# A change to a kernel

A Trainium2 kernel in raw Bass. Each change is traced through the code before it is run; then its result is given, and at the end why.

## The inputs

From the reference program:

~~~python
kernel_name = 'mk_xattn_seq_d2_seqx_r4_f3f353'
~~~

The reference program's inputs, by name, type and shape:

~~~text
x: float32 [8, 100, 512]
ctx_2048: float32 [8, 361, 512]
L0_xattn_w_q: float32 [512, 512]
L0_xattn_w_k: float32 [512, 512]
L0_xattn_w_v: float32 [512, 512]
L0_xattn_w_o: float32 [512, 512]
L0_xattn_alpha: float32 []
L1_xattn_ln1_scale: float32 [512]
L1_xattn_ln1_offset: float32 [512]
L1_xattn_wq1: float32 [512, 2048]
L1_xattn_bq1: float32 [2048]
L1_xattn_wk1: float32 [512, 2048]
L1_xattn_bk1: float32 [2048]
L1_xattn_wv1: float32 [512, 2048]
L1_xattn_bv1: float32 [2048]
L1_xattn_wo1: float32 [2048, 512]
L1_xattn_bo1: float32 [512]
L1_xattn_bias_k1: float32 [1, 1, 16, 128]
L1_xattn_bias_v1: float32 [1, 1, 16, 128]
L1_xattn_ln2_scale: float32 [512]
L1_xattn_ln2_offset: float32 [512]
L1_xattn_wq2: float32 [512, 2048]
L1_xattn_bq2: float32 [2048]
L1_xattn_wk2: float32 [512, 2048]
L1_xattn_bk2: float32 [2048]
L1_xattn_wv2: float32 [512, 2048]
L1_xattn_bv2: float32 [2048]
L1_xattn_wo2: float32 [2048, 512]
L1_xattn_bo2: float32 [512]
L1_xattn_bias_k2: float32 [1, 1, 16, 128]
L1_xattn_bias_v2: float32 [1, 1, 16, 128]
L1_xattn_ln_mlp_scale: float32 [512]
L1_xattn_ln_mlp_offset: float32 [512]
L1_xattn_w_fc1: float32 [512, 2048]
L1_xattn_b_fc1: float32 [2048]
L1_xattn_w_fc2: float32 [2048, 512]
L1_xattn_b_fc2: float32 [512]
~~~

## The kernel

This version passes the check below. Parts that the changes do not touch are left out, as marked.

~~~python
from contextlib import ExitStack
import numpy as np
import concourse.bass as bass
from concourse import mybir
F32 = mybir.dt.float32
F32R = mybir.dt.float32r
ACT = mybir.ActivationFunctionType
ALU = mybir.AluOpType
AX_X = mybir.AxisListType.X
P = 128
B, L, D = 8, 100, 512
S = 361
T = S + 1
H = 16
DC = D // P
HALVES = 2
TURNS = HALVES
NB = B // HALVES
N = NB * L
NQ = N // 2
# ... lines 21 to 23 left out
PAIRS = H // 2
STEPS = 2 * NB
# ... lines 26 to 31 left out
Y_BANKS = (5, 6, 3, 4, 5, 6, 7, 3)
WQ, WK, WV, WO = range(4)
SCALE_COL, OFFSET_COL, RES_COL = range(3)
def build(nc, xT_d, ctxT_d, ctx_d, l0w_d, alpha_d, pair_w_d, cols_d, rows_d, norm_d, mlp_w_d, mlp_b_d, out_d):
    with ExitStack() as ctx:
        def sb(name, shape, dt=F32, stack=ctx):
            return stack.enter_context(nc.sbuf_tensor(name, shape, dt))
        def split(name, shape, stack=ctx):
            return sb(name + "_hi", shape, F32R, stack), sb(name + "_lo", shape, F32R, stack)
        def sem(name):
            return ctx.enter_context(nc.semaphore(name))
        ident = sb("ident", [P, P])
        mean_w = sb("mean_w", [P, P])
        zero_col = sb("zero_col", [P, 1])
# ... lines 46 to 56 stand in the diff
        c_hi, c_lo = split("ctxT", [P, DC, NB * T])
        r_hi, r_lo = split("ctx_rows", [P, NB * 3, D])
        with ExitStack() as before_turns:
# ... lines 60 to 83 stand in the diff
            rstd = sb("rstd", [P, 2, NQ], F32, norm)
        with ExitStack() as mlp:
            gelu = sb("gelu", [P, 2, N], F32, mlp)
            g_hi, g_lo = split("g", [P, 2, N], mlp)
            x_next = sb("x_next", [P, DC, N], F32, mlp)
            w1_hi, w1_lo = split("w1", [P, 2, D], mlp)
            w2_hi, w2_lo = split("w2", [P, 2, D], mlp)
            y_out = sb("y_out", [P, DC, N], F32, mlp)
        u_hi, u_lo = split("u", [P, DC, 2, N])
# ... lines 93 to 104 stand in the diff
        def sems(names):
            return [sem(n) for n in names.split()]
        const_ready, const0, x_ready = sems("const_ready const0 x_ready")
        alpha_ld, cols_ld, mlp_b_ld, ct_ld, cr_clear = sems("alpha_ld cols_ld mlp_b_ld ct_ld cr_clear")
        x_ld = [sem(f"x_ld{j}") for j in range(2)]
        xn_ld = sem("xn_ld")
        cr_ld = sem("cr_ld")
        l0w_ld = [sem(f"l0w_ld{j}") for j in range(2 * DC)]
        x_hi_s, x_lo_s, ct_hi_s, ct_lo_s, cr_hi_s, cr_lo_s = sems("x_hi_s x_lo_s ct_hi_s ct_lo_s cr_hi_s cr_lo_s")
# ... lines 114 to 121 stand in the diff
        vb_ld, dv_s, dv_hi_s, dv_lo_s = sems("vb_ld dv_s dv_hi_s dv_lo_s")
        bq_ready, bk_ready, bv_ready, kcol_hi, kcol_lo = sems("bq_ready bk_ready bv_ready kcol_hi kcol_lo")
        q_mm, q_hi_s, q_lo_s, k_mm, k_hi_s, k_lo_s = sems("q_mm q_hi_s q_lo_s k_mm k_hi_s k_lo_s")
        s_mm, s_max, s_neg, s_exp, s_rcp, s_norm = sems("s_mm s_max s_neg s_exp s_rcp s_norm")
        pt_mm, pt_hi_s, pt_lo_s, pb_s, u_mm, u_hi_s, u_lo_s = sems("pt_mm pt_hi_s pt_lo_s pb_s u_mm u_hi_s u_lo_s")
        o_mm, o_hi_s, o_lo_s, y_mm, y_add = sems("o_mm o_hi_s o_lo_s y_mm y_add")
        mstage_ld = [sem(f"mstage_ld{j}") for j in range(4)]
        w1_hi_s, w2_hi_s, w1_ready, w2_ready, mlp_b_ready = sems("w1_hi_s w2_hi_s w1_ready w2_ready mlp_b_ready")
        g_mm, g_gelu, g_hi_s, g_lo_s, m_mm, m_add = sems("g_mm g_gelu g_hi_s g_lo_s m_mm m_add")
# ... lines 131 to 135 left out
        def chunk(ap, c):
            return ap[:, c * P:(c + 1) * P]
        def piece(n):
            return slice(n * NQ, (n + 1) * NQ)
        def added(half, l):
            return half * (LAYERS * PAIRS * 8) + l * (PAIRS * 8) + TURNS * DC
        def batch(b):
            return slice(b * L, (b + 1) * L)
# ... lines 144 to 244 left out
        def _(pool):
            def copy(out, in_):
                return nc.gpsimd.tensor_tensor(out, in_, zero_col[0:in_.shape[0], :].broadcast_to(tuple(in_.shape)), ALU.add)
# ... lines 248 to 255 left out
            def ctx_rows_lo(b, done):
                pool.wait_ge(cr_hi_s, done + 1)
                nc.gpsimd.tensor_tensor(r_lo[0:CH, 3 * b:3 * b + 3, :], cr_stage[0:CH, :, :],
                                        r_hi[0:CH, 3 * b:3 * b + 3, :].bitcast(F32), ALU.subtract).then_inc(cr_lo_s, 1)
            def split_one(hi, lo, slot, u, hi_s, done, pairs_before):
                copy(hi, stage[slot][:, u, :]).then_inc(hi_s, 1)
                pool.wait_ge(hi_s, pairs_before * 2 + (u + 1))
                nc.gpsimd.tensor_tensor(lo, stage[slot][:, u, :], hi.bitcast(F32), ALU.subtract).then_inc(done, 1)
# ... lines 264 to 272 left out
            with pool.Fori(0, HALVES) as half:
                with pool.Fori(0, LAYERS) as l:
# ... lines 275 to 287 left out
                    def split_wv(pair, first):
                        pool.wait_ge(stage_ld[0], (pg + pair) * 32 + 16)
                        for u in range(2):
                            wait(pool, o_mm, (pg + pair) * 2, u - 1, first)
                            split_one(wv_hi[:, u, :], wv_lo[:, u, :], 0, u, wv_hi_s, wv_done, pg + pair)
                    def split_wo(pair, u, first):
                        if u == 0:
# ... lines 295 to 313 stand in the diff
                        split_wk(pair + 1, False)
                        split_wv(pair, first)
                    split_pair(0, True, False)
                    split_pair(1, False, False)
                    with pool.Fori(2, PAIRS - 1) as pair:
# ... lines 319 to 325 stand in the diff
                    pool.wait_ge(w1_hi_s, fb + (k + 1))
                    nc.gpsimd.tensor_tensor(w1_lo[:, k % 2, :], mlp_stage[k % 4][:, 0, :],
                                            w1_hi[:, k % 2, :].bitcast(F32), ALU.subtract).then_inc(w1_ready, 1)
                def w2_low(fb, k):
                    pool.wait_ge(w2_hi_s, fb + (k + 1))
                    nc.gpsimd.tensor_tensor(w2_lo[:, k % 2, :], mlp_stage[k % 4][:, 1, :],
                                            w2_hi[:, k % 2, :].bitcast(F32), ALU.subtract).then_inc(w2_ready, 1)
# ... lines 333 to 348 left out
        def _(pe):
            def mm3(out, w_hi, w_lo, x_hi, x_lo, start=True, stop=True):
                pe.matmul(out, w_hi, x_hi, start=start, stop=False)
                pe.matmul(out, w_hi, x_lo, start=False, stop=False)
                return pe.matmul(out, w_lo, x_hi, start=False, stop=stop)
            def product(out, w_hi, w_lo, x_hi, x_lo):
                for c in range(DC):
                    mm = mm3(out, w_hi(c), w_lo(c), x_hi(c), x_lo(c), start=(c == 0), stop=(c == DC - 1))
                return mm
            def single_head():
                for j in range(2):
                    for c in range(DC):
                        pe.wait_ge(l0w_ld[j * DC + c], 32)
                        for g in range(DC):
                            mm = pe.matmul(bank[j * DC + g], chunk(l0w[2 * j][:, c, :], g), l0w[2 * j + 1][:, c, :],
                                           start=(c == 0), stop=(c == DC - 1))
                            if c == DC - 1:
                                mm.then_inc(lw_mm, 1)
                def scores0(turn, b):
                    pe.wait_ge(ct_lo_s, turn * NB + b + 1)
# ... lines 369 to 371 left out
                for turn in range(TURNS):
                    xs_hi, xs_lo = ((h_hi, h_lo), (x1_hi, x1_lo))[turn]
                    pe.wait_ge(x_lo_s, turn + 1)
                    if turn == 0:
                        pe.wait_ge(lw_lo, DC)
                    else:
                        pe.wait_ge(y_add, DC)
                    for m in range(DC):
                        product(bank[m][:, 0:N], lambda c: chunk(qk_hi[:, c, :], m), lambda c: chunk(qk_lo[:, c, :], m),
# ... lines 381 to 387 stand in the diff
                        pe.wait_ge(ls_norm, done + 1)
                        for t, (t0, rows) in enumerate(CHUNKS):
                            mm = pe.transpose(bank[6][0:rows, t * L:(t + 1) * L], prob0[0:L, t0:t0 + rows],
                                              ident[0:L, 0:L])
                        mm.then_inc(lp_mm, 1)
                        if b + 1 < NB:
# ... lines 394 to 398 left out
                        for m in range(DC):
                            for t, (_, rows) in enumerate(CHUNKS):
                                mm = mm3(bank[7][:, m * L:(m + 1) * L], chunk(r_hi[0:rows, 3 * b + t, :], m),
                                         chunk(r_lo[0:rows, 3 * b + t, :], m), p0_hi[0:rows, t, :], p0_lo[0:rows, t, :],
                                         start=(t == 0), stop=(t == 2))
                        mm.then_inc(lu_mm, 1)
                    pe.wait_ge(lu_lo, turn * NB + NB)
                    for m in range(DC):
                        product(bank[m][:, 0:N], lambda c: chunk(vo_hi[:, c, :], m), lambda c: chunk(vo_lo[:, c, :], m),
                                lambda c: h_hi[:, c, :], lambda c: h_lo[:, c, :]).then_inc(ld_mm, 1)
            def norm_sums(k2, between=None):
                for n in range(2):
                    for c in range(DC):
                        mm = pe.matmul(bank[5 + n][:, 0:NQ], mean_w[:, :], xT[:, c, piece(n)], start=(c == 0),
                                       stop=(c == DC - 1))
                    mm.then_inc(n_mean, 1)
                if between is not None:
                    between()
                for n in range(2):
                    pe.wait_ge(n_sq, k2 + n + 1)
                    for c in range(DC):
                        mm = pe.matmul(bank[3 + n][:, 0:NQ], mean_w[:, :], sq[:, n, c, :], start=(c == 0),
                                       stop=(c == DC - 1))
                    mm.then_inc(n_var, 1)
            def layer(half, l):
# ... lines 424 to 437 left out
                pe.wait_ge(n_lo, half * 6 + l * 2 + 2)
                pe.wait_ge(cr_lo_s, ctx_parts(half))
                def queries(pair2, u, r):
                    pe.wait_ge(wq_done, pair2 + (u + 1))
                    product(bank[R_BANK + r][:, 0:N], lambda c: chunk(wq_hi[:, u, :], c), lambda c: chunk(wq_lo[:, u, :], c),
                            lambda c: h_hi[:, c, :], lambda c: h_lo[:, c, :]).then_inc(q_mm, 1)
                def prob_rows(st, i, first):
                    pe.wait_ge(s_norm, st + (i + 1))
                    wait(pe, pt_lo_s, st, i, first)
                    for t, (t0, rows) in enumerate(CHUNKS):
                        mm = pe.transpose(bank[PT_BANK][0:rows, t * L:(t + 1) * L], prob[0:L, t0:t0 + rows],
                                          ident[0:L, 0:L])
                    mm.then_inc(pt_mm, 1)
                def attend(st, b, first, added_before=None):
                    pe.wait_ge(pt_lo_s, st + (2 * b + 2))
                    if added_before is not None:
                        pe.wait_ge(y_add, added_before)
                    for m in range(DC):
                        if m % 2 == 0:
                            wait(pe, u_lo_s, st, 2 * b - 1 + m // 2, first)
                        out = bank[U_BANK + m // 2][:, (m % 2) * 2 * L:(m % 2 + 1) * 2 * L]
                        for t, (_, rows) in enumerate(CHUNKS):
                            mm = mm3(out, chunk(r_hi[0:rows, 3 * b + t, :], m), chunk(r_lo[0:rows, 3 * b + t, :], m),
# ... lines 461 to 478 stand in the diff
                    for m in range(DC):
                        y = u * DC + m
                        if st is not None and y in (2, 3, 7):
                            pe.wait_ge(u_lo_s, st + {2: 1, 3: 2, 7: 3}[y])
# ... lines 483 to 489 stand in the diff
                    st = pg * STEPS
                    ya = added(half, l) + (pair - 1) * 8
                    for i in range(STEPS):
                        if not (first and i < 2):
                            keys(pair, i, first)
                        if i == 0:
                            if not first:
                                attend((pg - 1) * STEPS, 2, False, ya)
                            queries(pg * 2, 0, 1)
                        if i == 1:
                            queries(pg * 2, 1, 0)
# ... lines 501 to 507 stand in the diff
                            project(pg, ya, 0, st)
                        if i == 7 and not first:
                            project(pg, ya, 1, st)
# ... lines 511 to 516 left out
                def scores_at(pg, i, first):
# ... lines 518 to 523 left out
                    mm3(bank[S_BANK][0:L, 0:T], q_hi[:, u, batch(b)], q_lo[:, u, batch(b)],
                        k_hi[:, u, :], k_lo[:, u, :]).then_inc(s_mm, 1)
                ends_apart(pe, PAIRS, pair_steps)
                end = ph * PAIRS + (PAIRS - 1)
                ya = added(half, l) + (PAIRS - 1) * 8
# ... lines 529 to 537 stand in the diff
                pe.wait_ge(x_ready, x_is(half, LAYERS))
                norm_sums(half * 6 + 4)
                pe.wait_ge(n_lo, half * 6 + 6)
                def hidden(fb, u, first):
                    pe.wait_ge(w1_ready, fb + (u + 1))
                    wait(pe, g_gelu, fb, u - 1, first)
                    product(bank[u % 2][:, 0:N], lambda c: chunk(w1_hi[:, u % 2, :], c),
# ... lines 545 to 565 left out
        def _(act):
            def copy(out, in_):
                return nc.scalar.activation(out, in_, ACT.Copy)
            def split_ctx_hi(b, done):
                act.wait_ge(ct_ld, done * 16 + 16)
                copy(c_hi[:, :, b * T + 1:(b + 1) * T], ct_stage[:, :, :]).then_inc(ct_hi_s, 1)
                act.wait_ge(cr_ld, done * 48 + 48)
                copy(r_hi[0:CH, 3 * b:3 * b + 3, :], cr_stage[0:CH, :, :]).then_inc(cr_hi_s, 1)
            def single_head():
# ... lines 575 to 578 left out
                def weights_hi(j):
                    for g in range(j * DC, j * DC + DC):
                        act.wait_ge(lw_mm, g + 1)
                        copy((qk_hi, vo_hi)[j][:, g % DC, :], bank[g]).then_inc(lw_hi, 1)
                def queries_hi(turn):
                    for m in range(DC):
                        act.wait_ge(lq_mm, turn * DC + m + 1)
                        copy(q2_hi[:, m, :], bank[m][:, 0:N]).then_inc(lq_hi, 1)
                def exp0(turn, b):
                    act.wait_ge(ls_neg, turn * NB + b + 1)
# ... lines 589 to 591 left out
                def batches(turn, between):
                    exp0(turn, 0)
                    for b in range(NB):
                        act.wait_ge(lp_mm, turn * NB + b + 1)
                        copy(p0_hi[0:CH, :, :].rearrange("p t q -> p (t q)"), bank[6][0:CH, 0:3 * L]).then_inc(lp_hi, 1)
                        if b + 1 < NB:
                            exp0(turn, b + 1)
                        act.wait_ge(lu_mm, turn * NB + b + 1)
                        copy(h_hi[:, :, batch(b)], bank[7][:, 0:DC * L].rearrange("p (m q) -> p m q", q=L))\
                            .then_inc(lu_hi, 1)
                        between(b)
                act.wait_ge(x_ld[0], 16)
                copy(h_hi[:, :, :], xT[:, :, :]).then_inc(x_hi_s, 1)
                split_ctx_hi(0, 0)
                split_ctx_hi(1, 1)
                weights_hi(0)
# ... lines 608 to 620 stand in the diff
                after_squares()
                for n in range(2):
# ... lines 623 to 632 stand in the diff
                    pg = ph * PAIRS + pair
                    st = pg * STEPS
                    u = i % 2
                    act.wait_ge(k_mm, st + (i + 1))
                    if i == 0:
                        act.wait_ge(bk_ready, pg + 1)
# ... lines 639 to 645 stand in the diff
                    act.wait_ge(s_neg, st + (i + 1))
                    wait(act, pt_mm, st, i, first)
                    stat = stats[0:L, i % 2, :]
                    nc.scalar.activation(prob[0:L, :], bank[S_BANK][0:L, 0:T], ACT.Exp, bias=stat[:, 1:2],
                                         scale=HEAD_SCALE, accum_out=stat[:, 2:3]).then_inc(s_exp, 1)
                def prob_hi(pg, i, first):
                    b, u = divmod(i, 2)
                    act.wait_ge(pt_mm, pg * STEPS + (i + 1))
                    if u == 0:
                        wait(act, pb_s, pg * NB, b, first)
                    copy(pT_hi[0:CH, :, u, :], bank[PT_BANK][0:CH, 0:3 * L].rearrange("p (t q) -> p t q", q=L))\
                        .then_inc(pt_hi_s, 1)
                def attended_hi(st, b):
                    for a in range(2):
                        act.wait_ge(u_mm, st + (2 * b + a + 1))
                        copy(u_hi[:, 2 * a:2 * a + 2, :, batch(b)],
                             bank[U_BANK + a][:, 0:4 * L].rearrange("p (m u q) -> p m u q", u=2, q=L)).then_inc(u_hi_s, 1)
                def outputs_hi(pg, u):
# ... lines 664 to 672 stand in the diff
                    if u == 0:
                        act.wait_ge(bq_ready, pg + 1)
                    nc.scalar.activation(q_hi[:, u, :], bank[R_BANK + r][:, 0:N], ACT.Identity,
                                         bias=bq_c[:, u:u + 1]).then_inc(q_hi_s, 1)
                def pair_steps(pair, first, last):
                    pg = ph * PAIRS + pair
# ... lines 679 to 704 left out
                end = ph * PAIRS + (PAIRS - 1)
# ... lines 706 to 712 left out
            def mlp_block(half):
                def w1_high(quad, k, first):
                    act.wait_ge(mstage_ld[k % 4], half * (QUADS * 16) + (quad + k // 4) * 16 + 16)
                    wait(act, g_mm, half * FB + quad * 4, k - 1, first)
                    copy(w1_hi[:, k % 2, :], mlp_stage[k % 4][:, 0, :]).then_inc(w1_hi_s, 1)
                def w2_high(quad, k, first):
                    act.wait_ge(mstage_ld[k % 4], half * (QUADS * 16) + (quad + k // 4) * 16 + 16)
                    wait(act, m_mm, (half * FB + quad * 4) * DC, (k - 1) * DC, first)
                    copy(w2_hi[:, k % 2, :], mlp_stage[k % 4][:, 1, :]).then_inc(w2_hi_s, 1)
                def first_weights():
# ... lines 723 to 729 stand in the diff
                    for u in range(4):
                        act.wait_ge(g_mm, fb + (u + 1))
                        act.wait_ge(mlp_b_ready, fb + (u + 1))
                        wait(act, g_lo_s, fb, u - 1, first)
                        nc.scalar.activation(gelu[:, u % 2, :], bank[u % 2][:, 0:N], ACT.Gelu,
                                             bias=mlp_b_c[:, u % 2:u % 2 + 1])\
# ... lines 736 to 738 left out
                        copy(g_hi[:, u % 2, :], gelu[:, u % 2, :]).then_inc(g_hi_s, 1)
# ... lines 740 to 743 left out
                        b = {(True, False, 1): 1, (False, True, 0): 2, (False, True, 2): 3}.get((first, last, u))
                        if b is not None:
                            split_ctx_hi(b, half * NB + (TURNS * NB + b))
# ... lines 747 to 753 stand in the diff
                mlp_block(half)
        @block.vector
        def _(dve):
            sub = ALU.subtract
            def low(out, value, hi):
                return nc.vector.tensor_tensor(out, value, hi.bitcast(F32), sub)
            def low_biased(out, value, bias, hi):
                return nc.vector.scalar_tensor_tensor(out=out, in0=value, scalar=bias, in1=hi.bitcast(F32), op0=ALU.add,
                                                      op1=sub)
            def block_done():
                nc.vector.memset(flag[:, :], 0.0).then_inc(x_ready, 1)
            def maxima(st, scores, scale, mm, max_s, neg_s, count):
                dve.wait_ge(mm, count)
                nc.vector.reduce_max(st[:, 0:1], scores, AX_X).then_inc(max_s, 1)
                dve.wait_ge(max_s, count)
                nc.vector.tensor_scalar(st[:, 1:2], st[:, 0:1], -scale, None, ALU.mult).then_inc(neg_s, 1)
            def normalise(st, p, exp_s, rcp_s, norm_s, count):
                dve.wait_ge(exp_s, count)
                nc.vector.reciprocal(st[:, 3:4], st[:, 2:3]).then_inc(rcp_s, 1)
                dve.wait_ge(rcp_s, count)
                nc.vector.tensor_scalar(p, p, st[:, 3:4], None, ALU.mult).then_inc(norm_s, 1)
            def split_ctx_lo(b, done):
                dve.wait_ge(ct_hi_s, done + 1)
                ctx_b = slice(b * T + 1, (b + 1) * T)
# ... lines 778 to 784 stand in the diff
                        low((qk_lo, vo_lo)[j][:, g % DC, :], bank[g], (qk_hi, vo_hi)[j][:, g % DC, :]).then_inc(lw_lo, 1)
                def queries_lo(turn):
                    for m in range(DC):
                        dve.wait_ge(lq_hi, turn * DC + m + 1)
                        low(q2_lo[:, m, :], bank[m][:, 0:N], q2_hi[:, m, :]).then_inc(lq_lo, 1)
# ... lines 790 to 794 left out
                def batches(turn, between):
                    softmax0(turn, 0)
                    for b in range(NB):
                        dve.wait_ge(lp_hi, turn * NB + b + 1)
                        low(p0_lo[0:CH, :, :].rearrange("p t q -> p (t q)"), bank[6][0:CH, 0:3 * L],
                            p0_hi[0:CH, :, :].rearrange("p t q -> p (t q)")).then_inc(lp_lo, 1)
                        if b + 1 < NB:
                            softmax0(turn, b + 1)
                        dve.wait_ge(lu_hi, turn * NB + b + 1)
                        low(h_lo[:, :, batch(b)], bank[7][:, 0:DC * L].rearrange("p (m q) -> p m q", q=L),
                            h_hi[:, :, batch(b)]).then_inc(lu_lo, 1)
                        between(b)
                def residual(turn, x):
                    for m in range(DC):
                        dve.wait_ge(ld_mm, turn * DC + m + 1)
                        nc.vector.scalar_tensor_tensor(out=xT[:, m, :], in0=bank[m][:, 0:N], scalar=alpha_col[:, 0:1],
                                                       in1=x[:, m, :], op0=ALU.mult, op1=ALU.add).then_inc(y_add, 1)
                dve.wait_ge(x_hi_s, 1)
                low(h_lo[:, :, :], xT[:, :, :], h_hi[:, :, :]).then_inc(x_lo_s, 1)
                split_ctx_lo(0, 0)
                split_ctx_lo(1, 1)
# ... lines 816 to 830 stand in the diff
                block_done()
            def norm_dve(k2, norms, between):
                for n in range(2):
# ... lines 834 to 861 stand in the diff
                    src = cols[:, kind, bass.ds(l * H + (pair * 2 + u), n)]
                    return nc.vector.tensor_scalar(out, src, 0.0, None, ALU.add).then_inc(ready, 1)
                def keys_lo(pair, i):
                    pg = ph * PAIRS + pair
# ... lines 866 to 869 left out
                    if i < 2:
                        column(k_hi[:, u, 0:1], BIAS_K, pair, kcol_hi, 1, u)
                        dve.wait_ge(kcol_hi, pg * 2 + (u + 1))
                        low(k_lo[:, u, 0:1], cols[:, BIAS_K, bass.ds(l * H + (pair * 2 + u), 1)], k_hi[:, u, 0:1])\
                            .then_inc(kcol_lo, 1)
# ... lines 875 to 880 stand in the diff
                def prob_lo(pg, i):
                    b, u = divmod(i, 2)
                    dve.wait_ge(pt_hi_s, pg * STEPS + (i + 1))
                    low(pT_lo[0:CH, :, u, :], bank[PT_BANK][0:CH, 0:3 * L].rearrange("p (t q) -> p t q", q=L),
# ... lines 885 to 892 stand in the diff
                        low(u_lo[:, 2 * a:2 * a + 2, :, batch(b)],
                            bank[U_BANK + a][:, 0:4 * L].rearrange("p (m u q) -> p m u q", u=2, q=L),
# ... lines 895 to 904 stand in the diff
                def pair_steps(pair, first, last):
                    pg = ph * PAIRS + pair
                    st = pg * STEPS
                    for i in range(STEPS):
# ... lines 909 to 921 left out
                        if i == 2:
                            if not last:
                                dve.wait_ge(q_lo_s, pg * 2 + 2)
# ... lines 925 to 930 stand in the diff
                            outputs_lo(pg, 0)
                        if i == 4 or i == 6:
                            attended_lo(st, i // 2 - 2)
                        if i == 5 and not first:
                            add_pieces(pg, 0)
                            outputs_lo(pg, 1)
# ... lines 937 to 946 left out
                def first_keys():
                    dve.wait_ge(bk_ready, ph * PAIRS + 1)
# ... lines 949 to 953 left out
                ends_apart(dve, PAIRS, pair_steps)
                end = ph * PAIRS + (PAIRS - 1)
                attended_lo(end * STEPS, 2)
# ... lines 957 to 969 stand in the diff
                nc.vector.memset(cr_stage[:, :, :], 0.0).then_inc(cr_clear, 1)
                norm_dve(half * 6 + 4, half * 3 + 2, lambda: None)
                def bias(f, u):
                    nc.vector.tensor_scalar(mlp_b_c[:, u % 2:u % 2 + 1], mlp_b[:, bass.ds(f, 1)], 0.0, None, ALU.add)\
                      .then_inc(mlp_b_ready, 1)
                def gate_lo(fb, u):
                    dve.wait_ge(g_hi_s, fb + (u + 1))
                    low(g_lo[:, u % 2, :], gelu[:, u % 2, :], g_hi[:, u % 2, :]).then_inc(g_lo_s, 1)
                def mlp_dve(quad, first, last):
                    fb = half * FB + quad * 4
                    for u in range(4):
# ... lines 981 to 986 left out
                        for m in range(DC):
                            dve.wait_ge(m_mm, fb * DC + (u * DC + m + 1))
                            nc.vector.tensor_tensor((y_out if last and u == 3 else xT)[:, m, :], bank[2 + m][:, 0:N],
                                                    xT[:, m, :], ALU.add).then_inc(m_add, 1)
                        b = {(True, False, 1): 1, (False, True, 0): 2, (False, True, 2): 3}.get((first, last, u))
                        if b is not None:
                            split_ctx_lo(b, half * NB + (TURNS * NB + b))
                bias(0, 0)
                bias(1, 1)
                split_ctx_lo(0, half * NB + TURNS * NB)
                gate_lo(half * FB, 0)
                ends_apart(dve, QUADS, mlp_dve)
# ... lines 999 to 1004 stand in the diff
            dve.wait_ge(mlp_b_ld, 16)
            with dve.Fori(0, HALVES) as half:
# ... lines 1007 to 1053 left out
~~~

## The check

Each version is built for the chip and then run in the instruction-level simulator with its race detector on. The run must end, and the outputs must be finite and agree with the reference within bounds. A version can fail by a data race, a semaphore race, a deadlock, NaN or inf, wrong values, a read of memory that it has not written, or a refusal by the build. The simulator fills memory that was never written with NaN and refuses most reads of bytes that still belong to an earlier tile. The race detector takes semaphore waits and drains, with what follows from them, as order. Queue order serves between TensorE's matmuls and transposes, except in the row-tile case below; on another engine it does not order a compute instruction's write after an earlier compute instruction's read, whatever the distance. It also counts as data races, when nothing orders them, two engines on one PSUM bank and 32-partition quadrant, reads included; two matmuls from different row tiles of one tiling mode into one bank and quadrant; and two Pool instructions in which different Q7 cores both read or both write the same 16 partitions, the cores being counted from each operand's start partition. A wait on an engine's compute instruction covers its earlier compute instructions. Most reads of SBUF or PSUM bytes last written under another tensor's name are refused, padding included.

## Change 1, to the kernel above

~~~diff
--- before.py
+++ after.py
@@ -46,11 +46,14 @@
         eps_col = sb("eps_col", [P, 1])
         alpha_col = sb("alpha_col", [P, 1])
         flag = sb("flag", [P, 1])
+        unused = sb("unused", [P, 1])
         stats = sb("stats", [P, 2, 4])
         norm_p = sb("norm_p", [P, DC, 3])
         cols = sb("cols", [P, 4, LAYERS * H])
         bq_c, bk_c, bv_c = (sb(n, [P, 2]) for n in ("bq_c", "bk_c", "bv_c"))
         mlp_b = sb("mlp_b", [P, FB])
+        dv3 = sb("dv3", [65, 2 * P], F32R)
+        pb3 = sb("pb3", [65, 2, N], F32R)
         mlp_b_c = sb("mlp_b_c", [P, 2])
         xT = sb("xT", [P, DC, N])
         h_hi, h_lo = split("h", [P, DC, N])
@@ -60,24 +63,24 @@
             l0w = [sb(f"l0w{j}", [P, DC, D], F32, before_turns) for j in range(4)]
         with ExitStack() as second_turn:
             x1 = sb("x1", [P, DC, N], F32, second_turn)
+            prob0 = sb("prob0", [P, T], F32, second_turn)
+            p0_hi, p0_lo = split("p0", [P, 3, L], second_turn)
             x1_hi, x1_lo = split("x1", [P, DC, N], second_turn)
         with ExitStack() as first_block:
             sb("l0w_space", [P, 4 * DC * D], F32, first_block)
             qk_hi, qk_lo = split("w_qk", [P, DC, D], first_block)
             vo_hi, vo_lo = split("w_vo", [P, DC, D], first_block)
             q2_hi, q2_lo = split("q2", [P, DC, N], first_block)
-            prob0 = sb("prob0", [P, T], F32, first_block)
-            p0_hi, p0_lo = split("p0", [P, 3, L], first_block)
             ct_stage = sb("ct_stage", [P, DC, S], F32, first_block)
             cr_stage = sb("cr_stage", [P, 3, D], F32, first_block)
         with ExitStack() as mlp_only:
             more_stages = [sb(f"stage{j}", [P, 2, D], F32, mlp_only) for j in (2, 3)]
         wv_hi, wv_lo = split("wv", [P, 2, D])
+        wo_hi, wo_lo = split("wo", [P, D])
         stage = [sb(f"stage{j}", [P, 2, D]) for j in range(2)]
         mlp_stage = stage + more_stages
         wq_hi, wq_lo = split("wq", [P, 2, D])
         wk_hi, wk_lo = split("wk", [P, 2, D])
-        wo_hi, wo_lo = split("wo", [P, D])
         with ExitStack() as norm:
             cen = sb("cen", [P, 2, DC, NQ], F32, norm)
             sq = sb("sq", [P, 2, DC, NQ], F32, norm)
@@ -93,12 +96,10 @@
         pT_hi, pT_lo = split("pT", [P, 3, 2, L])
         prob = sb("prob", [P, T])
         q_hi, q_lo = split("q", [P, 2, N])
-        o_hi, o_lo = split("o", [P, N])
+        dv = sb("dv", [1, 2 * P])
         k_hi, k_lo = split("k", [P, 2, T])
-        pb_hi, pb_lo = split("pb", [1, 2, N])
+        o_hi, o_lo = split("o", [P, 2, N])
         vb_rows = sb("vb_rows", [1, 2, 2 * P])
-        dv = sb("dv", [1, 2 * P])
-        dv_hi, dv_lo = split("dvs", [1, 2 * P])
         psum = ctx.enter_context(nc.psum_tensor("psum", [P, 8, 512], F32))
         bank = [psum[:, j, :] for j in range(8)]
         K_BANK, S_BANK, PT_BANK, U_BANK, R_BANK = 0, 1, 2, 3, 5
@@ -114,8 +115,8 @@
         lw_mm, lw_hi, lw_lo, lq_mm, lq_hi, lq_lo = sems("lw_mm lw_hi lw_lo lq_mm lq_hi lq_lo")
         ls_mm, ls_max, ls_neg, ls_exp, ls_rcp, ls_norm = sems("ls_mm ls_max ls_neg ls_exp ls_rcp ls_norm")
         lp_mm, lp_hi, lp_lo, lu_mm, lu_hi, lu_lo, ld_mm = sems("lp_mm lp_hi lp_lo lu_mm lu_hi lu_lo ld_mm")
-        norm_ld, n_mean, n_cen, n_sq, n_var, n_sd, n_rstd, n_scaled, n_full, n_hi, n_lo, n_res = sems(
-            "norm_ld n_mean n_cen n_sq n_var n_sd n_rstd n_scaled n_full n_hi n_lo n_res")
+        norm_ld, n_mean, n_cen, n_sq, n_var, n_sd, n_rstd, n_scaled, n_by_scale, n_hi, n_lo, n_res = sems(
+            "norm_ld n_mean n_cen n_sq n_var n_sd n_rstd n_scaled n_by_scale n_hi n_lo n_res")
         stage_ld = [sem(f"stage_ld{j}") for j in range(2)]
         wq_hi_s, wk_hi_s, wv_hi_s, wo_hi_s = sems("wq_hi_s wk_hi_s wv_hi_s wo_hi_s")
         wq_done, wk_done, wv_done, wo_done = sems("wq_done wk_done wv_done wo_done")
@@ -295,19 +296,9 @@
                             pool.wait_ge(stage_ld[0], (pg + pair) * 32 + 32)
                         wait(pool, y_mm, (pg + pair) * 8, 4 * u, first)
                         split_one(wo_hi[:, :], wo_lo[:, :], 0, u, wo_hi_s, wo_done, pg + pair)
-                    def bias_rows(pair):
-                        pool.wait_ge(vb_ld, (pg + pair) * 16 + 16)
-                        nc.gpsimd.tensor_tensor(dv[:, :], vb_rows[:, 1, :], vb_rows[:, 0, :], ALU.subtract)\
-                          .then_inc(dv_s, 1)
-                        pool.wait_ge(dv_s, pg + pair + 1)
-                        copy(dv_hi[:, :], dv[:, :]).then_inc(dv_hi_s, 1)
-                        pool.wait_ge(dv_hi_s, pg + pair + 1)
-                        nc.gpsimd.tensor_tensor(dv_lo[:, :], dv[:, :], dv_hi[:, :].bitcast(F32), ALU.subtract)\
-                          .then_inc(dv_lo_s, 1)
                     def split_pair(pair, first, last):
                         if not first:
                             split_wo(pair - 1, 0, isinstance(pair, int) and pair == 1)
-                            bias_rows(pair - 1)
                         split_wq(pair + 1, False)
                         if not first:
                             split_wo(pair - 1, 1, False)
@@ -319,7 +310,6 @@
                         split_pair(pair, False, False)
                     split_pair(PAIRS - 1, False, True)
                     split_wo(PAIRS - 1, 0, False)
-                    bias_rows(PAIRS - 1)
                     split_wo(PAIRS - 1, 1, False)
                 pool.wait_ge(x_ready, x_is(half, LAYERS))
                 def w1_low(fb, k):
@@ -381,7 +371,7 @@
                                 lambda c: xs_hi[:, c, :], lambda c: xs_lo[:, c, :]).then_inc(lq_mm, 1)
                     pe.wait_ge(lw_lo, 8)
                     pe.wait_ge(lq_lo, turn * DC + DC)
-                    pe.wait_ge(const_ready, 5)
+                    pe.wait_ge(const_ready, 7)
                     scores0(turn, 0)
                     for b in range(NB):
                         done = turn * NB + b
@@ -461,18 +451,19 @@
                                      pT_hi[0:rows, t, :, :], pT_lo[0:rows, t, :, :], start=(t == 0), stop=(t == 2))
                         if m % 2 == 1:
                             mm.then_inc(u_mm, 1)
-                def outputs(pg):
-                    pe.wait_ge(u_lo_s, pg * STEPS)
+                def outputs_part(pg, u, b0, b1):
+                    columns = slice(b0 * L, b1 * L)
+                    out = bank[R_BANK + 1 + u][:, columns]
+                    pe.wait_ge(u_lo_s, pg * STEPS - (STEPS - 2 * b1))
                     pe.wait_ge(dv_lo_s, pg)
-                    pe.wait_ge(pb_s, pg * NB)
-                    for u in range(2):
-                        pe.wait_ge(wv_done, pg * 2 - 1 + u)
-                        out = bank[R_BANK + 1 + u][:, 0:N]
-                        for c in range(DC):
-                            mm3(out, chunk(wv_hi[:, u, :], c), chunk(wv_lo[:, u, :], c), u_hi[:, c, u, :], u_lo[:, c, u, :],
-                                start=(c == 0), stop=False)
-                        mm3(out, dv_hi[0:1, u * P:(u + 1) * P], dv_lo[0:1, u * P:(u + 1) * P], pb_hi[0:1, u, :],
-                            pb_lo[0:1, u, :], start=False, stop=True).then_inc(o_mm, 1)
+                    pe.wait_ge(pb_s, pg * NB - (NB - b1))
+                    pe.wait_ge(wv_done, pg * 2 - 1 + u)
+                    for c in range(DC):
+                        mm3(out, chunk(wv_hi[:, u, :], c), chunk(wv_lo[:, u, :], c), u_hi[:, c, u, columns],
+                            u_lo[:, c, u, columns], start=(c == 0), stop=False)
+                    mm = pe.matmul(out, dv3[:, u * P:(u + 1) * P], pb3[:, u, columns], start=False, stop=True)
+                    if b1 == NB:
+                        mm.then_inc(o_mm, 1)
                 def project(pg, ya, u, st=None):
                     pe.wait_ge(o_lo_s, pg * 2 - 1 + u)
                     pe.wait_ge(wo_done, pg * 2 - 1 + u)
@@ -483,7 +474,7 @@
                         before = {4: 0, 5: 1, 7: 2}.get(y)
                         if before is not None:
                             pe.wait_ge(y_add, ya + (before + 1))
-                        mm3(bank[Y_BANKS[y]][:, 0:N], chunk(wo_hi, m), chunk(wo_lo, m), o_hi[:, :], o_lo[:, :])\
+                        mm3(bank[Y_BANKS[y]][:, 0:N], chunk(wo_hi, m), chunk(wo_lo, m), o_hi[:, u, :], o_lo[:, u, :])\
                             .then_inc(y_mm, 1)
                 def pair_steps(pair, first, last):
                     pg = ph * PAIRS + pair
@@ -501,7 +492,8 @@
                         if i == 2 and not first:
                             attend((pg - 1) * STEPS, 3, False)
                         if i == 3 and not first:
-                            outputs(pg)
+                            for head in range(2):
+                                outputs_part(pg, head, 0, NB)
                         if i == 4 or i == 6:
                             attend(st, i // 2 - 2, first, ya + 4 if i == 6 and not first else None)
                         if i == 5 and not first:
@@ -529,9 +521,12 @@
                 attend(end * STEPS, 2, False, ya)
                 prob_rows(end * STEPS, STEPS - 2, False)
                 scores_at(end, STEPS - 1, False)
+                for u in range(2):
+                    outputs_part(end + 1, u, 0, NB - 1)
                 prob_rows(end * STEPS, STEPS - 1, False)
                 attend(end * STEPS, 3, False)
-                outputs(end + 1)
+                for u in range(2):
+                    outputs_part(end + 1, u, NB - 1, NB)
                 project(end + 1, ya, 0)
                 project(end + 1, ya, 1)
             def mlp_block(half):
@@ -608,13 +603,18 @@
                 split_ctx_hi(2, 2)
                 weights_hi(1)
                 queries_hi(0)
-                split_ctx_hi(3, 3)
-                act.wait_ge(x_ld[1], 16)
-                copy(x1_hi[:, :, :], x1[:, :, :]).then_inc(x_hi_s, 1)
-                batches(0, lambda b: split_ctx_hi(b, NB + b))
+                def beside_first(b):
+                    split_ctx_hi((b + 3) % NB, 3 + b)
+                    if b == 1:
+                        act.wait_ge(x_ld[1], 16)
+                        copy(x1_hi[:, :, :], x1[:, :, :]).then_inc(x_hi_s, 1)
+                batches(0, beside_first)
                 queries_hi(1)
-                batches(1, lambda b: None)
-            def norm_act(k2, after_squares, after_roots):
+                batches(1, lambda b: split_ctx_hi(3, 7) if b == 0 else None)
+            def load_table(function):
+                nc.scalar.activation(unused[:, :], eps_col[:, :], function)
+            def norm_act(k2, after_squares, after_roots, next_function):
+                load_table(ACT.Sqrt)
                 for n in range(2):
                     act.wait_ge(n_cen, k2 + n + 1)
                     nc.scalar.activation(sq[:, n, :, :], cen[:, n, :, :], ACT.Square).then_inc(n_sq, 1)
@@ -623,10 +623,14 @@
                     act.wait_ge(n_var, k2 + n + 1)
                     nc.scalar.activation(rstd[:, n, :], bank[3 + n][:, 0:NQ], ACT.Sqrt, bias=eps_col[:, :])\
                       .then_inc(n_sd, 1)
+                load_table(next_function)
                 after_roots()
                 for n in range(2):
-                    act.wait_ge(n_full, k2 + n + 1)
-                    copy(h_hi[:, :, piece(n)], cen[:, n, :, :]).then_inc(n_hi, 1)
+                    act.wait_ge(n_scaled, k2 + n + 1)
+                    for c in range(DC):
+                        h = nc.scalar.activation(h_hi[:, c, piece(n)], cen[:, n, c, :], ACT.Identity,
+                                                 bias=norm_p[:, c, OFFSET_COL:OFFSET_COL + 1])
+                    h.then_inc(n_hi, 1)
             def layer(half, l):
                 ph = half * LAYERS + l
                 def keys_hi(pair, i, first):
@@ -639,7 +643,7 @@
                     wait(act, s_mm, st, i - 1, first)
                     nc.scalar.activation(k_hi[:, u, 1:T], bank[K_BANK][:, 1:T], ACT.Identity,
                                          bias=bk_c[:, u:u + 1]).then_inc(k_hi_s, 1)
-                norm_act(half * 6 + l * 2, lambda: keys_hi(0, 0, True), lambda: None)
+                norm_act(half * 6 + l * 2, lambda: keys_hi(0, 0, True), lambda: None, ACT.Exp)
                 act.wait_ge(n_lo, half * 6 + l * 2 + 2)
                 act.wait_ge(landed, half * (DC * 16) + 16)
                 def exps(st, i, first):
@@ -664,9 +668,7 @@
                     act.wait_ge(o_mm, pg * 2 - 1 + u)
                     if u == 0:
                         act.wait_ge(bv_ready, pg)
-                    else:
-                        act.wait_ge(y_mm, pg * 8 - 4)
-                    nc.scalar.activation(o_hi[:, :], bank[R_BANK + 1 + u][:, 0:N], ACT.Identity,
+                    nc.scalar.activation(o_hi[:, u, :], bank[R_BANK + 1 + u][:, 0:N], ACT.Identity,
                                          bias=bv_c[:, u:u + 1]).then_inc(o_hi_s, 1)
                 def q_hi_of(pg, u, r):
                     act.wait_ge(q_mm, pg * 2 + (u + 1))
@@ -723,7 +725,7 @@
                     w1_high(0, 0, True)
                     w2_high(0, 0, True)
                     w1_high(0, 1, True)
-                norm_act(half * 6 + 4, lambda: None, first_weights)
+                norm_act(half * 6 + 4, lambda: None, first_weights, ACT.Gelu)
                 act.wait_ge(n_lo, half * 6 + 6)
                 def mlp_act(quad, first, last):
                     fb = half * FB + quad * 4
@@ -747,7 +749,7 @@
                 split_ctx_hi(0, half * NB + TURNS * NB)
                 ends_apart(act, QUADS, mlp_act)
             single_head()
-            act.wait_ge(const_ready, 5)
+            act.wait_ge(const_ready, 7)
             with act.Fori(0, HALVES) as half:
                 with act.Fori(0, LAYERS) as l:
                     layer(half, l)
@@ -778,7 +780,6 @@
                 low(c_lo[:, :, ctx_b], ct_stage[:, :, :], c_hi[:, :, ctx_b]).then_inc(ct_lo_s, 1)
             def single_head():
                 nc.vector.memset(cr_stage[:, :, :], 0.0).then_inc(cr_clear, 1)
-                nc.vector.memset(prob0[:, 0:1], 0.0)
                 def weights_lo(j):
                     for g in range(j * DC, j * DC + DC):
                         dve.wait_ge(lw_hi, g + 1)
@@ -816,15 +817,18 @@
                 weights_lo(0)
                 split_ctx_lo(2, 2)
                 weights_lo(1)
+                nc.vector.memset(prob0[:, 0:1], 0.0)
                 queries_lo(0)
-                split_ctx_lo(3, 3)
-                dve.wait_ge(x_hi_s, 2)
-                low(x1_lo[:, :, :], x1[:, :, :], x1_hi[:, :, :]).then_inc(x_lo_s, 1)
-                batches(0, lambda b: split_ctx_lo(b, NB + b))
+                def beside_first(b):
+                    split_ctx_lo((b + 3) % NB, 3 + b)
+                    if b == 1:
+                        dve.wait_ge(x_hi_s, 2)
+                        low(x1_lo[:, :, :], x1[:, :, :], x1_hi[:, :, :]).then_inc(x_lo_s, 1)
+                batches(0, beside_first)
                 dve.wait_ge(alpha_ld, 16)
                 residual(0, xT)
                 queries_lo(1)
-                batches(1, lambda b: None)
+                batches(1, lambda b: split_ctx_lo(3, 7) if b == 0 else None)
                 dve.wait_ge(landed, 16)
                 residual(1, x1)
                 dve.wait_ge(y_add, TURNS * DC)
@@ -834,28 +838,31 @@
                     dve.wait_ge(n_mean, k2 + n + 1)
                     mean = bank[5 + n][:, 0:NQ].unsqueeze(1).broadcast_to((P, DC, NQ))
                     nc.vector.tensor_tensor(cen[:, n, :, :], xT[:, :, piece(n)], mean, sub).then_inc(n_cen, 1)
+                between()
                 dve.wait_ge(norm_ld, norms * 16 + 16)
-                dve.wait_ge(n_cen, k2 + 2)
+                for n in range(2):
+                    dve.wait_ge(n_sq, k2 + n + 1)
+                    for c in range(DC):
+                        f = nc.vector.tensor_scalar(cen[:, n, c, :], cen[:, n, c, :],
+                                                    norm_p[:, c, SCALE_COL:SCALE_COL + 1], None, ALU.mult)
+                    f.then_inc(n_by_scale, 1)
+                for n in range(2):
+                    dve.wait_ge(n_sd, k2 + n + 1)
+                    nc.vector.reciprocal(rstd[:, n, :], rstd[:, n, :]).then_inc(n_rstd, 1)
+                    dve.wait_ge(n_by_scale, k2 + n + 1)
+                    dve.wait_ge(n_rstd, k2 + n + 1)
+                    r = rstd[:, n, :].unsqueeze(1).broadcast_to((P, DC, NQ))
+                    nc.vector.tensor_tensor(cen[:, n, :, :], cen[:, n, :, :], r, ALU.mult).then_inc(n_scaled, 1)
+                for n in range(2):
+                    dve.wait_ge(n_hi, k2 + n + 1)
+                    for c in range(DC):
+                        f = low_biased(h_lo[:, c, piece(n)], cen[:, n, c, :], norm_p[:, c, OFFSET_COL:OFFSET_COL + 1],
+                                       h_hi[:, c, piece(n)])
+                    f.then_inc(n_lo, 1)
                 for c in range(DC):
                     r = nc.vector.tensor_scalar(xT[:, c, :], xT[:, c, :], norm_p[:, c, RES_COL:RES_COL + 1], None,
                                                 ALU.add)
                 r.then_inc(n_res, 1)
-                between()
-                for n in range(2):
-                    dve.wait_ge(n_sd, k2 + n + 1)
-                    nc.vector.reciprocal(rstd[:, n, :], rstd[:, n, :]).then_inc(n_rstd, 1)
-                    dve.wait_ge(n_rstd, k2 + n + 1)
-                    r = rstd[:, n, :].unsqueeze(1).broadcast_to((P, DC, NQ))
-                    nc.vector.tensor_tensor(cen[:, n, :, :], cen[:, n, :, :], r, ALU.mult).then_inc(n_scaled, 1)
-                    dve.wait_ge(n_scaled, k2 + n + 1)
-                    for c in range(DC):
-                        f = nc.vector.tensor_scalar(cen[:, n, c, :], cen[:, n, c, :],
-                                                    norm_p[:, c, SCALE_COL:SCALE_COL + 1],
-                                                    norm_p[:, c, OFFSET_COL:OFFSET_COL + 1], ALU.mult, ALU.add)
-                    f.then_inc(n_full, 1)
-                for n in range(2):
-                    dve.wait_ge(n_hi, k2 + n + 1)
-                    low(h_lo[:, :, piece(n)], cen[:, n, :, :], h_hi[:, :, piece(n)]).then_inc(n_lo, 1)
             def layer(half, l):
                 ph = half * LAYERS + l
                 def column(out, kind, pair, ready, n=2, u=0):
@@ -875,6 +882,14 @@
                 def queries_lo(pg, u, r):
                     dve.wait_ge(q_hi_s, pg * 2 + (u + 1))
                     low_biased(q_lo[:, u, :], bank[R_BANK + r][:, 0:N], bq_c[:, u:u + 1], q_hi[:, u, :]).then_inc(q_lo_s, 1)
+                def bias_rows(pairs_done):
+                    dve.wait_ge(vb_ld, pairs_done * 16)
+                    nc.vector.tensor_tensor(dv[:, :], vb_rows[:, 1, :], vb_rows[:, 0, :], sub).then_inc(dv_s, 1)
+                    dve.wait_ge(dv_s, pairs_done)
+                    nc.vector.tensor_copy(dv3[0:1, :], dv[:, :])
+                    nc.vector.tensor_copy(dv3[32:33, :], dv[:, :]).then_inc(dv_hi_s, 1)
+                    dve.wait_ge(dv_hi_s, pairs_done)
+                    low(dv3[64:65, :], dv[:, :], dv3[0:1, :]).then_inc(dv_lo_s, 1)
                 def softmax(st, i):
                     maxima(stats[0:L, i % 2, :], bank[S_BANK][0:L, 0:T], HEAD_SCALE, s_mm, s_max, s_neg, st + (i + 1))
                     normalise(stats[0:L, i % 2, :], prob[0:L, :], s_exp, s_rcp, s_norm, st + (i + 1))
@@ -885,8 +900,9 @@
                         pT_hi[0:CH, :, u, :]).then_inc(pt_lo_s, 1)
                     if u == 1:
                         dve.wait_ge(pt_lo_s, pg * STEPS + (i + 1))
-                        nc.vector.tensor_copy(pb_hi[0:1, :, batch(b)], pT_hi[0:1, 0, :, :].bitcast(F32))
-                        nc.vector.tensor_copy(pb_lo[0:1, :, batch(b)], pT_lo[0:1, 0, :, :].bitcast(F32)).then_inc(pb_s, 1)
+                        for row, part in ((0, pT_hi), (32, pT_lo), (64, pT_hi)):
+                            kept = nc.vector.tensor_copy(pb3[row:row + 1, :, batch(b)], part[0:1, 0, :, :].bitcast(F32))
+                        kept.then_inc(pb_s, 1)
                 def attended_lo(st, b):
                     for a in range(2):
                         dve.wait_ge(u_hi_s, st + (2 * b + a + 1))
@@ -895,10 +911,12 @@
                             u_hi[:, 2 * a:2 * a + 2, :, batch(b)]).then_inc(u_lo_s, 1)
                 def outputs_lo(pg, u):
                     dve.wait_ge(o_hi_s, pg * 2 - 1 + u)
-                    low_biased(o_lo[:, :], bank[R_BANK + 1 + u][:, 0:N], bv_c[:, u:u + 1], o_hi[:, :]).then_inc(o_lo_s, 1)
-                def add_pieces(pg, u):
+                    low_biased(o_lo[:, u, :], bank[R_BANK + 1 + u][:, 0:N], bv_c[:, u:u + 1], o_hi[:, u, :]).then_inc(o_lo_s, 1)
+                def add_pieces(pg, u, ya=None):
                     for m in range(DC):
                         y = u * DC + m
+                        if ya is not None:
+                            dve.wait_ge(y_add, ya + (m + 1))
                         dve.wait_ge(y_mm, pg * 8 + (y - 7))
                         nc.vector.tensor_tensor(xT[:, m, :], bank[Y_BANKS[y]][:, 0:N], xT[:, m, :], ALU.add)\
                           .then_inc(y_add, 1)
@@ -925,6 +943,7 @@
                                 column(bq_c[:, :], BQ, pair + 1, bq_ready)
                             if not first:
                                 column(bv_c[:, :], BV, pair - 1, bv_ready)
+                                bias_rows(pg)
                                 attended_lo((pg - 1) * STEPS, 3)
                         if i == 3 and not first:
                             dve.wait_ge(bv_ready, pg)
@@ -957,13 +976,14 @@
                 prob_lo(end, STEPS - 2)
                 softmax(end * STEPS, STEPS - 1)
                 column(bv_c[:, :], BV, PAIRS - 1, bv_ready)
+                bias_rows(end + 1)
                 prob_lo(end, STEPS - 1)
                 attended_lo(end * STEPS, 3)
                 dve.wait_ge(bv_ready, end + 1)
                 outputs_lo(end + 1, 0)
+                outputs_lo(end + 1, 1)
                 add_pieces(end + 1, 0)
-                outputs_lo(end + 1, 1)
-                add_pieces(end + 1, 1)
+                add_pieces(end + 1, 1, added(half, l) + (PAIRS - 1) * 8)
                 dve.wait_ge(y_add, added(half, l) + PAIRS * 8)
                 block_done()
             def mlp_block(half):
@@ -999,6 +1019,8 @@
                 dve.wait_ge(m_add, half * (FB * DC) + FB * DC)
                 nc.vector.tensor_copy(xT[:, :, :], x_next[:, :, :]).then_inc(x_ready, 1)
             nc.vector.memset(mean_w[:, :], 1.0 / D).then_inc(const_ready, 1)
+            nc.vector.memset(dv3[:, :].bitcast(F32), 0.0).then_inc(const_ready, 1)
+            nc.vector.memset(pb3[:, :, :].bitcast(F32), 0.0).then_inc(const_ready, 1)
             nc.vector.memset(eps_col[:, :], EPS).then_inc(const_ready, 1)
             single_head()
             dve.wait_ge(cols_ld, 16)
~~~

### Trace

1. Hunks in order.
- Tensors: `unused`, `dv3` [65,256], `pb3` [65,2,400] added; `prob0`, `p0` move to `second_turn`; `wo` moves before `stage`; `o` gains a head dimension; `dv` moves; old `pb`, `dvs` go.
- Semaphores: `n_full` becomes `n_by_scale`.
- Pool: `bias_rows` leaves for DVE. `const_ready` threshold goes 5 to 7.
- PE: `outputs` becomes `outputs_part`; one K=65 matmul replaces three K=1; the layer end splits the batches 3+1.
- ACT: context splits deferred, table preloads, offset folded into the `h_hi` copy, `y_mm` wait dropped.
- DVE: norm reordered, `RES_COL` add last, three-row `pb3` copies, adds reordered at the layer end.

2. Bytes, from the end of the permanent tensors. `l0w` takes 0-32768. `second_turn`: `x1` 0-6400, `prob0` to 7848, `p0` to about 10,290, `x1_hi` to about 16,700, `x1_lo` to about 23,100. That stays within `l0w`. `qk` is 32768-49152, `vo` to 65536, `q2` to 78336, `ct_stage` to 84112, `cr_stage` to about 90,270. Later tensors: `wv` 0-8192, `wo` to 12288, `stage` to 20480, `wq` to 28672, `wk` to 36864. Norm and MLP start at 36864 as before; MLP ends at 75648. Then, to within 100 bytes, `u` to 62464, `pT` 67264, `prob` 68712, `q` 75112, `dv` 76136, `k` 81928, `o` 88328, `vb_rows` 90376. The old top was about 95624, so about 5.2 KiB is freed against 4.2 KiB added. Space holds.

3. Does `prob0` collide with live `l0w`? The memset now follows `weights_lo(1)`, which waits `lw_hi` up to 8; that follows `lw_mm` 8, after every `l0w` read. ACT writes `prob0` and `p0_hi` after its own `lw_mm` 8. PE's transpose of column 0 waits `ls_norm`, a later DVE instruction. Closed.

4. Does `wk_lo` (32768-36864) destroy `qk_hi` in turn 1? The last readers of `qk` are the `lq_mm` products. The first stage loads are in left-out lines. The old `stage` span 8192-16384 covered `x1_hi` and `x1_lo`, read by those same products, so a guard sufficient for the old layout reaches `lq_mm` 8. `stage` still touches only `x1_hi/x1_lo`, missing `p0` by design. `wv` formerly covered `x1`, read until `residual(1, x1)`, which is later than every `p0` read; `wo` follows `wv` on Pool. No collision appears.

5. Does `o` over `ct_stage`/`cr_stage` race? Its first write follows PE's `cr_lo_s` wait and `o_mm`, with DVE's context reads before `n_cen`. The next context DMA sits in left-out lines; the DVE `cr_stage` memset comes after `block_done()`, hence after all `y_add`. `dv` overlaps the tail of `y_out`; ACT waits `landed` before the scores that lead to `bias_rows`. Nothing printed fails, though the DMA guard is unseen.

6. Deferred contexts. Turn 0: b=0 splits (3,3), b=1 (0,4), b=2 (1,5), b=3 (2,6); turn 1, b=0 splits (3,7). `scores0(0,3)` needs `ct_lo_s` 4, given at b=0, while PE issues it during b=2. `scores0(1,0)` needs 5, given at b=1. `scores0(1,3)` needs 8, given after turn 1 b=0 and issued at b=2. Each overwrite of batch b follows `lu_mm` for that batch. `x1_hi/lo` are ready at b=1, before turn 1. No cycle.

7. `dv3`. `bias_rows(pg)` waits `vb_ld` pg*16, then `dv_s`, then `dv_hi_s`, whose wait also covers the unmarked row-0 copy. Row values are hi, hi, lo against `pb3` rows hi, lo, hi: exactly the three old products. Middle rows are zeroed; `const_ready` 7 counts both memsets. Starts are 0, 32, 64, and `low(dv3[64:65], dv, dv3[0:1])` has both inputs in quadrant 0, so the Trainium skill's VectorE hang condition on unlike input quadrants is not met. K=65 starts at partition 0. Whether the builder objects to F32 zeros behind an F32R operand is not shown.

8. Could DVE rewrite `dv` or `dv3` too soon? Before the next `bias_rows`, DVE waited `o_hi_s` for both heads, hence `o_mm`, hence `dv_lo_s`. That orders the same-engine write after read as well. `pb3` batch 0 of pair pg is written after `pt_hi_s` for i=1; `attend(st,0)` at i=4 needs that transpose. Its exact PE line is left out, but the end sequence puts `prob_rows(i-2)` at step i, thus after `outputs_part` at i=3, unchanged by the diff.

9. End split, end=7, pg=8: `u_lo_s` 64-2=62 is batches 0-2; `pb_s` 32-1=31 likewise. DVE reaches `bias_rows(8)` after softmax 7, whose scores PE issued before the part; no deadlock. Banks 6, 7 were freed by `attend(..., ya)` waiting `y_add`. The second group's start clears the bank's bits, but as the PSUM page of the Trainium skill states, not the data; columns 0-299 are complete. `o_mm` rises only at b1=4, twice a pair.

10. Dropped `y_mm` wait: `o_hi[:,u]` is rewritten after `o_mm`, which PE completes after the former pair's projections. At the end `outputs_lo` 0 and 1 precede the adds; project's y=4 waits `y_add` ya+1, while DVE needs only y_mm 0-3 first. The second add waits ya+m+1 on its own chunk. Bank 6 for y=1 waits `o_lo_s`; bank 7 for y=6 waits the second. Clear.

11. Norm. Removed `n_cen` wait: DVE now waits `n_sq`, and ACT's square waited `n_cen`, so the in-place `cen` scale and the xT `RES_COL` write follow the reads. `n_by_scale` and `n_rstd` are both waited before the product. ACT's offset read follows `n_scaled`, itself after `norm_ld`. `(cen+offset)-h_hi` is the right low part. Later xT adds depend on DVE instructions after the RES add (`bq_ready`, `g_lo_s`), so its write is covered.

12. Does reloading `norm_p` meet the RES read, now after `n_lo`? The waiting line is left out. A guard on `n_lo` alone would race; `n_res` or `x_ready` would not. The printed lines do not decide it. `unused` is rewritten only after `n_var` or `n_lo`, chained behind the former write; `eps_col` follows `const_ready`.

13. Weighing: every printed order closes. The riskiest new access is the late `norm_p` RES read, followed by `wk_lo` over `qk_hi`. For the latter, the closing argument is the `lq_mm` dependence of stage reuse; for xT, `dve.wait_ge(n_sq, k2 + n + 1)` closes. The forecast is a pass, with a race over an unseen DMA guard as the main alternative.

Verdict before the run: it passes the check (chance of passing: 76 in 100).

### Result

The version passed the check.

## Why change 1 passed

A near version failed with a data race:

~~~text
RaceCondition: Single-core race (core 0)
WRITE(k_lo) without proper synchronization with prior op READ(cr_stage) which is Pool instruction #318, but this WRITE is only synchronized with Pool instructions through #317.
Prior Instruction I-982 :  PL TensorTensor wait:S[cr_hi_s]>=R[Pool_tmp_979] out=[dt.float32r@ctx_rows_lo_set+4608:[[6144, 121], [1, 1536]]] in=[dt.float32@cr_stage_set:[[1536, 121], [1, 1536]], dt.float32@ctx_rows_hi_set+4608:[[6144, 121], [1, 1536]]] op=AluOpType.subtract  update:S[cr_lo_s]++1
[cut]
~~~

From that version to this one:

~~~diff
--- before.py
+++ after.py
@@ -97,8 +97,8 @@
         prob = sb("prob", [P, T])
         q_hi, q_lo = split("q", [P, 2, N])
+        dv = sb("dv", [1, 2 * P])
+        k_hi, k_lo = split("k", [P, 2, T])
         o_hi, o_lo = split("o", [P, 2, N])
-        k_hi, k_lo = split("k", [P, 2, T])
         vb_rows = sb("vb_rows", [1, 2, 2 * P])
-        dv = sb("dv", [1, 2 * P])
         psum = ctx.enter_context(nc.psum_tensor("psum", [P, 8, 512], F32))
         bank = [psum[:, j, :] for j in range(8)]
~~~

The weak place is `cr_stage`, whose last reader is Pool's `ctx_rows_lo`. Counting from the end of the permanent tensors, `ct_stage` is at 78336-84112 and `cr_stage` at about 84112-90256.

In the near version `o` came first (about 75112-81512), so `k_hi` was at about 81512-84408 and `k_lo` at about 84408-87304, inside `cr_stage`. The message names this pair: a write of `k_lo` against Pool #318's read of `cr_stage`, synchronized only through #317. The keys start early: `keys_hi(0, 0, True)` runs inside `norm_act`, and on PE `pe.wait_ge(cr_lo_s, ctx_parts(half))` comes only after the `n_lo` wait. The write is likely one of DVE's first keys, whose caller is partly left out.

Here `dv` and `k` precede `o`: `k_hi` is at about 76136-79032, `k_lo` at about 79032-81928, both below 84112. Their `ct_stage` bytes are read by ACT and DVE, not Pool. `o` (about 81928-88328) takes most of the `cr_stage` bytes, and `vb_rows` (about 88328-90376) takes the rest; the DMA that fills `vb_rows` is in left-out lines. The first write of `o` waits `o_mm`, which PE raises after the `cr_lo_s` wait.

In the starting kernel `prob0` and `p0` still stood before the staging buffers, so `cr_stage` was at about 87960-94104 and `k_lo`, which ended at about 84104, stayed about 3,900 bytes below it. The deciding rule is the checker's: an overlapping write by another engine needs semaphore order after the earlier read. The message and the code show it.

On a chip. No chip run of this version is shown, and a pass in the simulator leaves that open.

The trace in hindsight. The forecast was right. Step 5 decided it for `o`: "follows PE's `cr_lo_s` wait and `o_mm`" is the order that protects the `cr_stage` bytes. The trace printed `k`'s place ("`k` to 81928") but never tested the early writes of `k` against `ct_stage` and `cr_stage`, the overlap the near version broke.

One small slip in step 2: "about 5.2 KiB is freed" should be 5248 bytes, 5.1 KiB. The conclusion is unchanged. Step 5 also left out `vb_rows`, which lies over the tail of `cr_stage`.

Steps 4, 5, 8 and 12 rested partly on left-out lines: the stage, context and `norm_p` load guards and PE's transpose position. The pass settles those doubts, and step 7's about F32 zeros behind an F32R operand, for the simulator and the build.

To carry over. When reordered or resized tensors land on the bytes of a freed staging buffer, recompute the offsets and, for each new occupant, find the wait between the staging buffer's last reader and that occupant's earliest write. A tensor written early, such as `k`, may lack the wait that a later one, such as `o`, inherits.
